# Decoder layer with gated scan, slot cross-attention and routed experts

A Trainium2 kernel in raw Bass, and a series of changes to it. Each change is traced through the code, then its result is given.

The kernel runs in consecutive blocks, each with one instruction queue per engine, and inside a block semaphores alone order the queues. The first block takes four sequences through a gated projection, a convolution and a scan, normalises the result in `res` and `x1t`, saves it to DRAM and forms the slots. A middle block iterates slot attention with a GRU over `ITERS` rounds. The last block adds the slots to the saved rows, normalises, transposes, routes the rows of each 128-row tile to their experts, accumulates them in `yg`, and stores a normalised `og`. Matrix operands that need more precision are split into a high and a low float32r part, such as `xs[0]` and `xs[1]`.

## The inputs

The reference program's inputs, by name, type and shape:

~~~text
x: float32 [4, 1024, 256]
ctx_1024: float32 [4, 64, 256]
L0_attn_W_in: float32 [512, 256]
L0_attn_conv_w: float32 [256, 1, 5]
L0_attn_conv_b: float32 [256]
L0_attn_a_param: float32 [256]
L0_attn_W_out: float32 [256, 256]
L0_attn_ln_w: float32 [256]
L0_attn_ln_b: float32 [256]
L0_xattn_Wq: float32 [256, 256]
L0_xattn_Wk: float32 [256, 256]
L0_xattn_Wv: float32 [256, 256]
L0_xattn_gru_wih: float32 [768, 256]
L0_xattn_gru_whh: float32 [768, 256]
L0_xattn_gru_bih: float32 [768]
L0_xattn_gru_bhh: float32 [768]
L0_xattn_slot_norm_w: float32 [256]
L0_xattn_input_norm_w: float32 [256]
L0_ffn_gate_w: float32 [8, 256]
L0_ffn_expert_w: float32 [8, 256, 256]
~~~

## The kernel

This version passes the check below. Parts that the changes do not touch are left out, as marked.

~~~python
from contextlib import ExitStack
import concourse.bass as bass
from concourse import mybir
ALU = mybir.AluOpType
ACT = mybir.ActivationFunctionType
F32 = mybir.dt.float32
F32R = mybir.dt.float32r
I32 = mybir.dt.int32
AX_X = mybir.AxisListType.X
P = 128
BANK = 512
EPS_LN = 1e-5
EPS_RMS = 1e-6
EPS_ATTN = 1e-6
B = 4
ITERS = 3
RSQRT_SEED = 0x5F3759DF
PASSES = ((0, 0), (1, 0), (0, 1))
def decoder_layer(nc, x, xT, ctxT, vecs, w_inT, w_outT, wq, wkT, wvT, wihT, whhT, gateT, expertT,
                  lnw, lnb, ident_in, order_in, out, x1_dram):
    TOK, D = x.shape
    M = ctxT.shape[1] // B
    T = TOK // B
    C = D // P
    J = T // BANK
    TJ = BANK // P
    NT = T // P
    G3 = wihT.shape[1]
    E = gateT.shape[1]
    K = 5
    HALO = K // 2
    V_CB, V_A, V_SN, V_IN, V_BIH, V_BHH = K, K + 1, K + 2, K + 3, K + 4, K + 7
    NV = K + 10
    STEPS = ITERS * B
    U = J * C
    SCALE = float(D) ** -0.5
# ... lines 37 to 41 left out
    def chunks(w):
        return w.rearrange("(c p) n -> p c n", p=P)
    root = ExitStack()
    with root:
        def space(stack):
            def sb(name, shape, dt=F32):
                return stack.enter_context(nc.sbuf_tensor(name, shape, dt))
            return sb
        def sem(name):
            return root.enter_context(nc.semaphore(name))
        sb = space(root)
        psum = root.enter_context(nc.psum_tensor("psum", [P, 8, BANK], F32))
# ... lines 54 to 74 left out
        RSQRT_OPS = 12
# ... lines 76 to 84 left out
        gate_mm, val_mm, gate_ev, val_ev = sem("gate_mm"), sem("val_mm"), sem("gate_ev"), sem("val_ev")
        tap_act, tap_pool, conv = sem("tap_act"), sem("tap_pool"), sem("conv")
        gated, scanned, y_hi, y_lo = sem("gated"), sem("scanned"), sem("y_hi"), sem("y_lo")
        out_mm, res_done, xb_done = sem("out_mm"), sem("res_done"), sem("xb_done")
        ln_chain, x1_ready, x1_saved = sem("ln_chain"), sem("x1_ready"), sem("x1_saved")
        x1_T, x1_ev = sem("x1_T"), sem("x1_ev")
        p1 = ExitStack()
        sb1 = space(p1)
# ... lines 93 to 109 left out
        ln2 = sb1("ln2", [P, 2, TJ])
        acol = sb1("acol", [P, C])
        spare = sb1("spare", [P, 1])
        raw_wi = res[:].rearrange("p t d -> p (t d)").rearrange("p (c n) -> p c n", c=C)
        raw_wo = x1t[:, 0:C, :]
        GB, VB, OB, TB = 0, 2, 4, 6
        TAPS = K - 2
        def is_first(b):
            return isinstance(b, int) and b == 0
        def known(k):
            return isinstance(k, int)
        with nc.Block() as block:
            @block.sync
            def _(sp):
                sp.dma_start(xF[:], xT_v[:, :, 0]).then_inc(x_in, 16)
                sp.dma_start(raw_wi, chunks(w_inT)).then_inc(w1_in, 16)
                sp.dma_start(raw_wo, chunks(w_outT)).then_inc(w1_in, 16)
                sp.dma_start(vec[:], vecs).then_inc(consts_in, 16)
                sp.dma_start(ident[:], ident_in).then_inc(consts_in, 16)
                sp.dma_start(order[:], order_in).then_inc(consts_in, 16)
                sp.dma_start(lw[:], lnw.partition_broadcast(P)).then_inc(consts_in, 16)
                sp.dma_start(lb[:], lnb.partition_broadcast(P)).then_inc(consts_in, 16)
                sp.dma_start(xt[:], x_v[:, 0]).then_inc(xt_in, 16)
                def save_block(b, j):
                    sp.wait_ge(x1_ready, J * b + j + 1)
                    sp.dma_start(x1_v[:, b, j * TJ:(j + 1) * TJ], x1t[:]).then_inc(x1_saved, 16)
                def load_fm(b):
                    sp.wait_ge(x_lo, b)
                    sp.dma_start(xF[:], xT_v[:, :, b]).then_inc(x_in, 16)
                def load_tm(b):
                    save_block(b - 1, 0)
                    save_block(b - 1, 1)
                    sp.dma_start(xt[:], x_v[:, b]).then_inc(xt_in, 16)
                load_fm(1)
                with sp.Fori(1, B - 1) as b:
                    load_fm(b + 1)
                    load_tm(b)
                load_tm(B - 1)
                save_block(B - 1, 0)
                save_block(B - 1, 1)
                sp.wait_ge(x1_saved, 16 * J * B)
            @block.scalar
            def _(act):
                def split_x(b):
                    act.wait_ge(x_in, 16 * b + 16)
                    if not is_first(b):
                        act.wait_ge(val_mm, J * C * b)
                    act.activation(xs[0][:], xF[:], ACT.Copy).then_inc(x_hi, 1)
                def values(b):
                    for c in range(C):
                        n = C * b + c
                        if not is_first(b):
                            act.wait_ge(y_lo, n - C + 1)
                            act.wait_ge(conv, TAPS * (n - C + 1))
                        for j in range(J):
                            act.wait_ge(gate_mm, J * n + j + 1)
                            act.activation(g[:, c, j * BANK:(j + 1) * BANK], psum[:, GB + j, :],
                                           ACT.Sigmoid).then_inc(gate_ev, 1)
                        for j in range(J):
                            act.wait_ge(val_mm, J * n + j + 1)
                            act.activation(val[:, c, HALO + j * BANK:HALO + (j + 1) * BANK],
                                           psum[:, VB + j, :], ACT.Copy).then_inc(val_ev, 1)
                        act.wait_ge(val_ev, J * n + J)
                        act.activation(cv[:, c, :], val[:, c, 0:T], ACT.Identity, bias=col(c, V_CB),
                                       scale=col(c, 0)).then_inc(tap_act, 1)
                        for j in range(J):
                            if not (is_first(b) and c == 0 and j == 0):
                                act.wait_ge(tap_pool, J * n + j)
                            act.activation(tap[:], val[:, c, K - 1 + j * BANK:K - 1 + (j + 1) * BANK],
                                           ACT.Copy, scale=col(c, K - 1)).then_inc(tap_act, 1)
                def split_y(b):
                    for c in range(C):
                        act.wait_ge(scanned, C * b + c + 1)
                        if not is_first(b):
                            act.wait_ge(out_mm, NT * b)
                        act.activation(ys[0][:, c, :], g[:, c, :], ACT.Copy).then_inc(y_hi, 1)
                def new_slots(b):
                    for j in range(J):
                        m = J * b + j
                        if not is_first(b):
                            act.wait_ge(s_lo, J * b)
                        for t in range(TJ):
                            i = NT * b + TJ * j + t
                            act.wait_ge(x1_T, i + 1)
                            act.activation(snew[:, j, :, t * P:(t + 1) * P],
                                           psum[:, TB + t % 2, 0:D].rearrange("p (c t) -> p c t", c=C),
                                           ACT.Copy).then_inc(x1_ev, 1)
                        act.wait_ge(x1_ev, NT * b + TJ * (j + 1))
                        act.activation(slots[0][:, :, b, j * BANK:(j + 1) * BANK], snew[:, j, :, :],
                                       ACT.Copy).then_inc(s_hi, 1)
                        if not (is_first(b) and j == 0):
                            act.wait_ge(ssum_done, m)
                        act.activation(sq[:], snew[:, j, :, :], ACT.Square).then_inc(sq_done, 1)
                act.wait_ge(w1_in, 32)
                act.activation(wi[0][:], raw_wi, ACT.Copy).then_inc(w1_hi, 1)
                act.activation(wo[0][:], raw_wo, ACT.Copy).then_inc(w1_hi, 1)
                act.wait_ge(consts_in, 80)
                act.activation(acol[:], vec[:, :, V_A], ACT.Tanh).then_inc(consts_set, 1)
                split_x(0)
                act.wait_ge(consts_set, 7)
                values(0)
                split_x(1)
                split_y(0)
                def step(b):
                    values(b)
                    if not known(b) or b + 1 < B:
                        split_x(b + 1)
                    split_y(b)
                    new_slots(b - 1)
                step(1)
                with act.Fori(2, B - 1) as b:
                    step(b)
                step(B - 1)
                new_slots(B - 1)
            @block.gpsimd
            def _(pool):
                def split_x(b):
                    pool.wait_ge(x_hi, b + 1)
                    pool.tensor_tensor(xs[1][:], xF[:], xs[0][:].bitcast(F32), ALU.subtract).then_inc(x_lo, 1)
                def values(b):
                    for c in range(C):
                        for j in range(J):
                            n = C * b + c
                            pool.wait_ge(tap_act, (J + 1) * n + 2 + j)
                            part = cv[:, c, j * BANK:(j + 1) * BANK]
                            pool.tensor_tensor(part, part, tap[:], ALU.add).then_inc(tap_pool, 1)
                    for c in range(C):
                        pool.wait_ge(conv, TAPS * (C * b + c + 1))
                        pool.tensor_tensor(cv[:, c, :], cv[:, c, :], g[:, c, :], ALU.mult).then_inc(gated, 1)
                def split_y(b):
                    for c in range(C):
                        pool.wait_ge(y_hi, C * b + c + 1)
                        pool.tensor_tensor(ys[1][:, c, :], g[:, c, :], ys[0][:, c, :].bitcast(F32),
                                           ALU.subtract).then_inc(y_lo, 1)
                def add_bias(b):
                    for j in range(J):
                        pool.wait_ge(res_done, NT * b + TJ * (j + 1))
                        part = xt[:, j * TJ:(j + 1) * TJ, :]
                        bias = lb[:].rearrange("p (a d) -> p a d", a=1).broadcast_to([P, TJ, D])
                        pool.tensor_tensor(part, part, bias, ALU.add).then_inc(xb_done, 1)
                def new_slots(b):
                    for j in range(J):
                        m = J * b + j
                        pool.wait_ge(s_hi, m + 1)
                        cols = slice(j * BANK, (j + 1) * BANK)
                        pool.tensor_tensor(slots[1][:, :, b, cols], snew[:, j, :, :],
                                           slots[0][:, :, b, cols].bitcast(F32), ALU.subtract).then_inc(s_lo, 1)
                        pool.wait_ge(sq_done, m + 1)
                        pool.tensor_tensor(rstd[:, b, cols], sq[:, 0, :], sq[:, 1, :],
                                           ALU.add).then_inc(ssum_done, 1)
                pool.memset(mean_r[:].bitcast(F32), 1.0 / D).then_inc(consts_set, 1)
                pool.memset(ones_r[:].bitcast(F32), 1.0).then_inc(consts_set, 1)
                pool.memset(val[:, :, 0:HALO], 0.0).then_inc(consts_set, 1)
                pool.memset(val[:, :, HALO + T:], 0.0).then_inc(consts_set, 1)
                pool.memset(epsc[:, 0:1], EPS_RMS).then_inc(consts_set, 1)
                pool.memset(epsc[:, 1:2], EPS_ATTN).then_inc(consts_set, 1)
                split_x(0)
                values(0)
                split_x(1)
                split_y(0)
                def step(b):
                    values(b)
                    if not known(b) or b + 1 < B:
                        split_x(b + 1)
                    add_bias(b - 1)
                    split_y(b)
                    new_slots(b - 1)
                step(1)
                with pool.Fori(2, B - 1) as b:
                    step(b)
                step(B - 1)
                add_bias(B - 1)
                new_slots(B - 1)
            @block.tensor
            def _(pe):
                def project(b):
                    pe.wait_ge(x_hi, b + 1)
                    pe.wait_ge(x_lo, b + 1)
                    for c in range(C):
                        n = C * b + c
                        for bank, done, free, at in ((GB, gate_mm, gate_ev, c * P), (VB, val_mm, val_ev, D + c * P)):
                            for j in range(J):
                                if not (is_first(b) and c == 0):
                                    pe.wait_ge(free, J * (n - 1) + j + 1)
                                todo = [(k, w, d) for k in range(C) for w, d in PASSES]
                                for i, (k, w, d) in enumerate(todo):
                                    last = pe.matmul(psum[:, bank + j, :], wi[w][:, k, at:at + P],
                                                     xs[d][:, k, j * BANK:(j + 1) * BANK],
                                                     start=i == 0, stop=i == len(todo) - 1)
                                last.then_inc(done, 1)
                def output(b):
                    pe.wait_ge(y_hi, C * b + C)
                    pe.wait_ge(y_lo, C * b + C)
                    for t in range(NT):
                        if not (is_first(b) and t < 2):
                            pe.wait_ge(res_done, NT * b + max(t - 1, 0))
                        todo = [(k, w, d) for k in range(C) for w, d in PASSES]
                        for i, (k, w, d) in enumerate(todo):
                            last = pe.matmul(psum[:, OB + t % 2, 0:D], ys[d][:, k, t * P:(t + 1) * P],
                                             wo[w][:, k, :], start=i == 0, stop=i == len(todo) - 1)
                        last.then_inc(out_mm, 1)
                    for j in range(J):
                        pe.wait_ge(x1_ready, J * b + j + 1)
                        for t in range(TJ):
                            i = TJ * j + t
                            if not (is_first(b) and i < 2):
                                pe.wait_ge(x1_ev, NT * b + max(i - 1, 0))
                            for c in range(C):
                                last = pe.transpose(psum[:, TB + t % 2, c * P:(c + 1) * P],
                                                    x1t[:, t, c * P:(c + 1) * P], ident[:])
                            last.then_inc(x1_T, 1)
                pe.wait_ge(consts_in, 80)
                pe.wait_ge(w1_hi, 2)
                pe.wait_ge(w1_lo, 2)
                project(0)
                project(1)
                output(0)
                with pe.Fori(2, B) as b:
                    project(b)
                    output(b - 1)
                output(B - 1)
            @block.vector
            def _(dve):
                def values(b):
                    for c in range(C):
                        n = C * b + c
                        dve.wait_ge(tap_pool, J * n + J)
                        for i, k in enumerate(range(1, K - 1)):
                            dve.scalar_tensor_tensor(out=cv[:, c, :], in0=val[:, c, k:k + T], scalar=col(c, k),
                                                     in1=cv[:, c, :], op0=ALU.mult, op1=ALU.add).then_inc(conv, 1)
                            if i < TAPS - 1:
                                dve.wait_ge(conv, TAPS * n + i + 1)
                    for c in range(C):
                        n = C * b + c
                        dve.wait_ge(gated, n + 1)
                        dve.tensor_tensor_scan(out=g[:, c, :], data0=acol[:, c:c + 1].broadcast_to([P, T]),
                                               data1=cv[:, c, :], initial=0.0, op0=ALU.mult,
                                               op1=ALU.add).then_inc(scanned, 1)
                def norms(b):
                    dve.wait_ge(xt_in, 16 * b + 16)
                    for j in range(J):
                        m = J * b + j
                        link = Chain(dve, ln_chain, m * (6 + 2 * RSQRT_OPS))
                        def stats():
                            for t in range(TJ):
                                last = dve.bn_stats(st6[:, t, :], res[:, t, :])
                            link(last)
                            dve.memset(spare[:], 0.0)
                            for t in range(TJ):
                                last = dve.bn_aggr(mv[:, t, :], st6[:, t, :])
                            link(last)
                            rsqrt_steps(dve, link, mv[:, :, 1], ln2[:, 0, :], ln2[:, 1, :], EPS_LN)
                        if not (is_first(b) and j == 0):
                            dve.wait_ge(x1_ready, m)
                        for t in range(TJ):
                            i = TJ * j + t
                            dve.wait_ge(out_mm, NT * b + i + 1)
                            dve.tensor_tensor(res[:, t, :], psum[:, OB + t % 2, 0:D], xt[:, i, :],
                                              ALU.add).then_inc(res_done, 1)
                        dve.wait_ge(res_done, NT * b + TJ * (j + 1))
                        stats()
                        for t in range(TJ):
                            last = dve.scalar_tensor_tensor(out=res[:, t, :], in0=res[:, t, :], scalar=mv[:, t, 0:1],
# ... lines 373 to 380 left out
                        stats()
                        if not (is_first(b) and j == 0):
                            dve.wait_ge(x1_T, TJ * m)
                            dve.wait_ge(x1_saved, 16 * m)
                        for t in range(TJ):
                            last = dve.tensor_scalar(x1t[:, t, :], res[:, t, :], mv[:, t, 0:1],
                                                     ln2[:, 0, t:t + 1], ALU.subtract, ALU.mult)
                        last.then_inc(x1_ready, 1)
                dve.wait_ge(w1_hi, 1)
                dve.tensor_tensor(wi[1][:], raw_wi, wi[0][:].bitcast(F32), ALU.subtract).then_inc(w1_lo, 1)
# ... lines 391 to 426 left out
        HG = G3 // 2
        mean_f = mean_r[:].bitcast(F32)
        with nc.Block() as block:
            @block.sync
            def _(sp):
                sp.dma_start(cx[:], chunks(ctxT)).then_inc(ctx_in, 16)
                sp.dma_start(whh_r[:], chunks(whhT)).then_inc(w2_in, 16)
                for w, src in ((wk_r, wkT), (wv_r, wvT), (wq_r, wq), (wih_r, wihT)):
                    sp.dma_start(w[:], chunks(src)).then_inc(ctx_in, 16)
            @block.scalar
            def _(act):
                act.wait_ge(ctx_in, 80)
                act.activation(cn[:], cx[:], ACT.Square).then_inc(ctx_sq, 1)
                act.wait_ge(ctx_ms, 1)
                act.activation(crs[:], psum[:, 0, 0:B * M], ACT.Ln, bias=epsc[:, 0:1]).then_inc(ctx_ln, 1)
                act.wait_ge(ctx_ln, 1)
                act.activation(crs[:], crs[:], ACT.Exp, scale=-0.5).then_inc(ctx_rs, 1)
                for c in range(C):
                    act.wait_ge(k_mm, c + 1)
                    act.activation(kT[:, c, :], psum[:, 1 + c, 0:B * M], ACT.Copy).then_inc(k_ev, 1)
                act.wait_ge(w2_in, 16)
                act.activation(wh[0][:], whh_r[:], ACT.Copy).then_inc(wh_hi, 1)
                for c in range(C):
                    act.wait_ge(fold_ev, c + 1)
                    for h in range(2):
                        act.activation(fold[0][:, c, :, h, :], fraw[:, c, :].rearrange("p (b m) -> p b m", b=B),
                                       ACT.Copy).then_inc(fold_hi, 1)
                for b in range(B):
                    for h in range(2):
                        i = 2 * b + h
                        act.wait_ge(vp_mm, i + 1)
                        act.activation(vp[0][:, b, h * HG:(h + 1) * HG], psum[:, 4 + i % 4, 0:HG],
                                       ACT.Copy).then_inc(vp_hi, 1)
# ... lines 460 to 523 left out
        score_mm, scaled, topped, exped, inverted = (
            sem("score_mm"), sem("scaled"), sem("topped"), sem("exped"), sem("inverted"))
        stack_hi, stack_lo, d_mm, d_ln, d_rd = sem("stack_hi"), sem("stack_lo"), sem("d_mm"), sem("d_ln"), sem("d_rd")
        attn_done, at_hi, at_lo = sem("attn_done"), sem("at_hi"), sem("at_lo")
        r_mm, hn_mm, xn_mm, z_mm = sem("r_mm"), sem("hn_mm"), sem("xn_mm"), sem("z_mm")
        r_act, z_act, n_act, t_dve, t2_dve = sem("r_act"), sem("z_act"), sem("n_act"), sem("t_dve"), sem("t2_dve")
        d_pool, e_dve, s_dve = sem("d_pool"), sem("e_dve"), sem("s_dve")
        ss_hi, ss_lo, ss_mm, ss_ln, rstd_done = (
            sem("ss_hi"), sem("ss_lo"), sem("ss_mm"), sem("ss_ln"), sem("rstd_done"))
        tmp = ExitStack()
        sb4 = space(tmp)
        rb, tb, nb, zb, db = (sb4(n, [P, C, BANK]) for n in ("rb", "tb", "nb", "zb", "db"))
        sc = sb4("sc", [P, T])
        stack = sb4("stack", [P, T], F32R)
        rd = sb4("rd", [P, T])
        an = sb4("an", [P, T])
        at = [sb4(f"at{i}", [P, T], F32R) for i in range(2)]
        ssp = [sb4("ss_hi_t", [P, T], F32R), sb4("ss_lo_t", [P, T], F32R)]
        sq2 = sb4("sq2", [P, J, C, BANK])
        small = sb4("small", [P, 4])
        LOW = slice(M, P)
        R_B, HN_B, XN_B, Z_B, S_B, Q_B = 0, 1, 2, 3, 4, 6
        def blk(j):
            return slice(j * BANK, (j + 1) * BANK)
        with nc.Block() as block:
            @block.tensor
            def _(pe):
                def scores(k, b):
                    pe.wait_ge(s_hi, J * k + J)
                    pe.wait_ge(s_lo, J * k + J)
                    if not (known(k) and k == 0):
                        pe.wait_ge(d_ln, k)
                    for j in range(J):
# ... lines 557 to 566 left out
                def mean_squares(f):
                    pe.wait_ge(ss_lo, f + 1)
                    if not (known(f) and f == 0):
                        pe.wait_ge(ss_ln, f)
                    for j in range(J):
# ... lines 572 to 575 left out
                def unit(k, b, q):
                    j, c = q // C, q % C
                    u = U * k + q
                    first = known(k) and k == 0 and q == 0
                    def hidden(gate):
                        return [(wh[w][:, i, gate * D + c * P:gate * D + (c + 1) * P], slots[d][:, i, b, blk(j)])
# ... lines 582 to 606 left out
                def step(k, b):
                    if not known(k) or k + 1 < STEPS:
                        scores(k + 1, (b + 1) % B)
                    unit(k, b, 0)
                    unit(k, b, 1)
                    if not known(k) or k + 1 < STEPS:
                        sums(k + 1)
                    unit(k, b, 2)
                    if not known(k) or k + 3 < STEPS:
                        mean_squares(k + 3)
                    unit(k, b, 3)
# ... lines 618 to 672 left out
                def step(k, b):
                    last = known(k) and k + 1 >= STEPS
                    r_gate(k, 0)
                    if not last:
                        exponentials(k + 1)
                    if not known(k) or k + 2 < STEPS:
                        rms(k + 2, (b + 2) % B)
                    nz_gates(k, 0)
                    if not known(k) or k + 3 < STEPS:
                        split_sums(k + 3, (b + 3) % B)
                    r_gate(k, 1)
                    nz_gates(k, 1)
                    if not last:
                        normaliser(k + 1)
                    r_gate(k, 2)
                    if not last:
                        attention_hi(k + 1, b + 1)
                    nz_gates(k, 2)
                    r_gate(k, 3)
                    finish(k, b, 0)
                    nz_gates(k, 3)
                    finish(k, b, 1)
# ... lines 695 to 729 left out
                def step(k, b):
                    for q in range(U):
                        difference(k, b, q)
                    for j in range(J):
                        finish(k, b, j)
# ... lines 735 to 742 left out
            def _(dve):
# ... lines 744 to 789 left out
                def step(k, b):
                    last = known(k) and k + 1 >= STEPS
                    if not last:
                        tops(k + 1, (b + 1) % B)
                    candidate(k, 0)
                    if not last:
                        weights(k + 1)
                    mix(k, 0)
                    if not known(k) or k + 3 < STEPS:
                        split_sums(k + 3, (b + 3) % B)
                    candidate(k, 1)
                    mix(k, 1)
                    if not last:
                        attention(k + 1)
                    candidate(k, 2)
                    if not last:
                        attention_lo(k + 1, b + 1)
                    mix(k, 2)
                    candidate(k, 3)
                    mix(k, 3)
# ... lines 810 to 815 left out
                for b in range(B):
                    step(b, b)
                with dve.Fori(1, ITERS - 1) as it:
                    for b in range(B):
                        step(B * it + b, b)
                for b in range(B):
                    step(B * (ITERS - 1) + b, b)
        tmp.close()
        p2.close()
        w3_in, w3_hi, w3_lo = sem("w3_in"), sem("w3_hi"), sem("w3_lo")
        x1_in3, u_done, u_T, w_done, front_chain, back_chain, x2_done = (
            sem("x1_in3"), sem("u_done"), sem("u_T"), sem("w_done"), sem("front_chain"), sem("back_chain"),
            sem("x2_done"))
        x2_T, x2_hi, x2_lo, g_mm, route, e_mm = (
            sem("x2_T"), sem("x2_hi"), sem("x2_lo"), sem("g_mm"), sem("route"), sem("e_mm"))
        acc, out_ready, out_saved = sem("acc"), sem("out_ready"), sem("out_saved")
        p3 = ExitStack()
        sb5 = space(p3)
        ew = [sb5(f"w_expert{i}", [P, C, E * D], F32R) for i in range(2)]
        gw = [sb5(f"w_gate{i}", [P, C, E], F32R) for i in range(2)]
        ew_raw = sb5("w_expert_raw", [P, C, E * D])
        gw_raw = sb5("w_gate_raw", [P, C, E])
        x1g = sb5("x1_group", [P, 2, TJ, D])
        ub = sb5("slots_group", [P, 2, C, BANK])
        wg = sb5("residual_group", [P, TJ, D])
        x2g = sb5("x2_group", [P, 2, TJ, D])
        x2s = [sb5(f"x2_fm{i}", [P, 2, C, P], F32R) for i in range(2)]
        yg = sb5("y_group", [P, TJ, D])
        og = sb5("out_group", [P, 2, TJ, D])
        st3 = sb5("st3", [P, TJ, 6])
        mv3 = sb5("mv3", [P, TJ, 2])
# ... lines 847 to 850 left out
        EP = E * D // BANK
        LN3_OPS = 2 + RSQRT_OPS
        T1, T2, EB = 0, 2, 4
        def group(b, j):
            if j + 1 < J:
                return b, j + 1
            return None if known(b) and b + 1 == B else (b + 1, 0)
        def nexttile(b, j, t):
            if t + 1 < TJ:
                return b, j, t + 1
            g_ = group(b, j)
            return g_ and (*g_, 0)
        def per_sequence(eng, step):
            step(0)
            with eng.Fori(1, B - 1) as b:
                step(b)
            step(B - 1)
        with nc.Block() as block:
            @block.sync
            def _(sp):
                def load(b, j):
                    sp.dma_start(x1g[:, j], x1_v[:, b, j * TJ:(j + 1) * TJ]).then_inc(x1_in3, 16)
                load(0, 0)
                sp.dma_start(gw_raw[:], chunks(gateT)).then_inc(w3_in, 16)
                sp.dma_start(ew_raw[:], chunks(expertT)).then_inc(w3_in, 16)
                def step(b):
                    for j in range(J):
                        i = J * b + j
                        g_ = group(b, j)
                        if g_:
                            sp.wait_ge(x1_in3, 16 * i + 16)
                            if not (known(b) and i == 0):
                                sp.wait_ge(w_done, TJ * i)
                            load(*g_)
                        sp.wait_ge(out_ready, i + 1)
                        sp.dma_start(out_v[:, b, j * TJ:(j + 1) * TJ], og[:, j]).then_inc(out_saved, 16)
                for b in range(B):
                    step(b)
                sp.wait_ge(out_saved, 16 * J * B)
            @block.gpsimd
            def _(pool):
                def step(b):
                    for j in range(J):
                        i = J * b + j
                        if not (known(b) and b == 0):
                            pool.wait_ge(u_T, TJ * (i - 1))
                        pool.tensor_tensor(ub[:, j], slots[0][:, :, b, blk(j)].bitcast(F32),
                                           slots[1][:, :, b, blk(j)].bitcast(F32), ALU.add).then_inc(u_done, 1)
                per_sequence(pool, step)
            @block.scalar
            def _(act):
                def split(b, j, t):
                    n = TJ * (J * b + j) + t
                    act.wait_ge(x2_T, n + 1)
                    if not (known(n) and n < 2):
                        act.wait_ge(e_mm, EP * (n - 1))
                    act.activation(x2s[0][:, t % 2], psum[:, T2 + t % 2, 0:D].rearrange("p (c t) -> p c t", c=C),
                                   ACT.Copy).then_inc(x2_hi, 1)
                act.wait_ge(w3_in, 32)
                act.activation(gw[0][:], gw_raw[:], ACT.Copy).then_inc(w3_hi, 1)
                act.activation(ew[0][:], ew_raw[:], ACT.Copy).then_inc(w3_hi, 1)
                split(0, 0, 0)
                def step(b):
                    for j in range(J):
                        for t in range(TJ):
                            nxt = nexttile(b, j, t)
                            if nxt:
                                split(*nxt)
                per_sequence(act, step)
            @block.tensor
            def _(pe):
                def slots_T(b, j, t):
                    i = J * b + j
                    n = TJ * i + t
                    if t == 0:
                        pe.wait_ge(u_done, i + 1)
                    if not (known(n) and n < 2):
                        pe.wait_ge(w_done, n - 1)
                    for c in range(C):
                        last = pe.transpose(psum[:, T1 + t % 2, c * P:(c + 1) * P], ub[:, j, c, t * P:(t + 1) * P],
                                            ident[:])
                    last.then_inc(u_T, 1)
                def x2_transpose(b, j, t):
                    i = J * b + j
                    n = TJ * i + t
                    if t == 0:
                        pe.wait_ge(x2_done, i + 1)
                    if not (known(n) and n < 2):
                        pe.wait_ge(x2_lo, n - 1)
# ... lines 940 to 952 left out
                def expert(b, j, t, pairs):
                    n = TJ * (J * b + j) + t
                    for p in pairs:
                        if not (known(n) and n == 0):
                            pe.wait_ge(acc, E * (n - 1) + 2 * p + 2)
                        todo = [(c, w, d) for c in range(C) for w, d in PASSES]
                        for i, (c, w, d) in enumerate(todo):
# ... lines 960 to 968 left out
                def step(b):
                    for j in range(J):
                        nxt = group(b, j)
                        for t in range(TJ):
                            if nxt and t < 2:
                                slots_T(*nxt, 2 * t)
                                slots_T(*nxt, 2 * t + 1)
                            tile = nexttile(b, j, t)
                            if tile:
                                x2_transpose(*tile)
                            expert(b, j, t, range(EP // 2))
                            if tile:
                                gate(*tile)
                            expert(b, j, t, range(EP // 2, EP))
                per_sequence(pe, step)
            @block.vector
            def _(dve):
                def residual(b, j, t):
                    i = J * b + j
                    n = TJ * i + t
                    if t == 0:
                        dve.wait_ge(x1_in3, 16 * i + 16)
                        if not (known(i) and i == 0):
                            dve.wait_ge(x2_done, i)
                    dve.wait_ge(u_T, n + 1)
                    dve.tensor_tensor(wg[:, t, :], psum[:, T1 + t % 2, 0:D], x1g[:, j, t, :],
                                      ALU.add).then_inc(w_done, 1)
                def statistics(link, src):
                    for t in range(TJ):
                        last = dve.bn_stats(st3[:, t, :], src[:, t, :])
                    link(last)
# ... lines 1000 to 1004 left out
                def front_statistics(b, j):
                    i = J * b + j
                    dve.wait_ge(w_done, TJ * i + TJ)
                    statistics(Chain(dve, front_chain, LN3_OPS * i), wg)
                def front_x2(b, j):
                    i = J * b + j
                    for t in range(TJ):
                        last = dve.tensor_scalar(x2g[:, j, t, :], wg[:, t, :], mv3[:, t, 0:1], ln3[:, 0, t:t + 1],
                                                 ALU.subtract, ALU.mult)
                    last.then_inc(x2_done, 1)
                def split(b, j, t):
                    n = TJ * (J * b + j) + t
# ... lines 1017 to 1019 left out
                def choose(b, j, t):
                    n = TJ * (J * b + j) + t
                    link = Chain(dve, route, 4 * n)
                    s, v = sel[:, t % 2], mx[:, t % 2]
                    scores = psum[:, T2 + t % 2, D:D + E]
                    dve.wait_ge(g_mm, n + 1)
                    link(dve.reduce_max(v[:, 0:1], scores, AX_X))
                    link(dve.scalar_tensor_tensor(out=s[:, 0, :], in0=scores, scalar=v[:, 0:1], in1=order[:],
                                                  op0=ALU.is_ge, op1=ALU.mult))
                    link(dve.reduce_max(v[:, 1:2], s[:, 0, :], AX_X))
                    link(dve.tensor_scalar(s[:, 1, :], s[:, 0, :], v[:, 1:2], None, ALU.is_equal))
                def combine(b, j, t, experts):
                    n = TJ * (J * b + j) + t
                    if t == 0 and 0 in experts and not (known(n) and n == 0):
                        dve.wait_ge(out_ready, J * b + j)
                    for e in experts:
                        dve.wait_ge(e_mm, EP * n + e // 2 + 1)
                        if e:
                            dve.wait_ge(acc, E * n + e)
                        dve.scalar_tensor_tensor(
                            out=yg[:, t, :], in0=psum[:, EB + e // 2, (e % 2) * D:(e % 2 + 1) * D],
                            scalar=sel[:, t % 2, 1, e:e + 1], in1=yg[:, t, :] if e else x2g[:, j, t, :],
                            op0=ALU.mult, op1=ALU.add).then_inc(acc, 1)
                def back(b, j):
                    i = J * b + j
                    dve.wait_ge(acc, E * TJ * (i + 1))
                    statistics(Chain(dve, back_chain, LN3_OPS * i), yg)
                    if not (known(b) and b == 0):
                        dve.wait_ge(out_saved, 16 * (i - 1))
                    for t in range(TJ):
                        last = dve.tensor_scalar(og[:, j, t, :], yg[:, t, :], mv3[:, t, 0:1], ln3[:, 0, t:t + 1],
                                                 ALU.subtract, ALU.mult)
                    last.then_inc(out_ready, 1)
                dve.wait_ge(w3_hi, 1)
                dve.tensor_tensor(gw[1][:], gw_raw[:], gw[0][:].bitcast(F32), ALU.subtract).then_inc(w3_lo, 1)
                dve.wait_ge(w3_hi, 2)
                dve.tensor_tensor(ew[1][:], ew_raw[:], ew[0][:].bitcast(F32), ALU.subtract).then_inc(w3_lo, 1)
                for t in range(TJ):
# ... lines 1058 to 1062 left out
                def step(b):
                    for j in range(J):
                        nxt = group(b, j)
                        for t in range(TJ):
                            if nxt and t < 2:
                                residual(*nxt, 2 * t)
                                residual(*nxt, 2 * t + 1)
                            if nxt and t == 2:
                                front_statistics(*nxt)
                                front_x2(*nxt)
                            tile = nexttile(b, j, t)
                            if tile:
                                split(*tile)
                            combine(b, j, t, range(E // 2))
                            if tile:
                                choose(*tile)
                            combine(b, j, t, range(E // 2, E))
                        back(b, j)
                per_sequence(dve, step)
        p3.close()
_NAMES = ['x', 'xT', 'ctxT', 'vecs', 'w_inT', 'w_outT', 'wq', 'wkT', 'wvT', 'wihT', 'whhT', 'gateT', 'expertT',
          'lnw', 'lnb', 'ident', 'order']
def kernel(x, ctx_1024, L0_attn_W_in, L0_attn_conv_w, L0_attn_conv_b, L0_attn_a_param, L0_attn_W_out, L0_attn_ln_w,
           L0_attn_ln_b, L0_xattn_Wq, L0_xattn_Wk, L0_xattn_Wv, L0_xattn_gru_wih, L0_xattn_gru_whh,
           L0_xattn_gru_bih, L0_xattn_gru_bhh, L0_xattn_slot_norm_w, L0_xattn_input_norm_w, L0_ffn_gate_w,
           L0_ffn_expert_w):
    import numpy as np
    import concourse.bacc as bacc
    from concourse import mybir
    from concourse.bass_utils import run_bass_kernel_spmd
# ... lines 1093 to 1095 left out
    vecs = np.concatenate(
# ... lines 1097 to 1099 left out
        axis=1).reshape(2, 128, -1).transpose(1, 0, 2)
    experts = np.asarray(L0_ffn_expert_w)
    n_exp = experts.shape[0]
    arrays = {
        'x': rows, 'xT': rows.T, 'ctxT': ctx_.reshape(-1, d).T, 'vecs': vecs,
# ... lines 1105 to 1107 left out
        'gateT': np.asarray(L0_ffn_gate_w).T,
        'expertT': experts.transpose(2, 0, 1).reshape(d, -1),
        'lnw': np.asarray(L0_attn_ln_w), 'lnb': np.asarray(L0_attn_ln_b),
        'ident': np.eye(128, dtype=np.float32),
        'order': np.tile(np.arange(n_exp, 0, -1, dtype=np.float32), (128, 1)),
# ... lines 1113 to 1115 left out
    for name in _NAMES:
        a = np.ascontiguousarray(arrays[name])
        maps[f"in_{name}"] = a
        args.append(nc.dram_tensor(f"in_{name}", a.shape, mybir.dt.from_np(a.dtype), kind="ExternalInput").ap())
    out = nc.dram_tensor("out_0", rows.shape, mybir.dt.float32, kind="ExternalOutput").ap()
    x1 = nc.dram_tensor("x1_scratch", rows.shape, mybir.dt.float32, kind="Internal").ap()
# ... lines 1122 to 1125 left out
~~~

## The check

Each version is built for the chip and then run in the instruction-level simulator with its race detector on. The run must end, and the outputs must be finite and agree with the reference within bounds. A version can fail by a data race (a PSUM bank conflict among them), a semaphore race, a deadlock, NaN or inf, wrong values, a read of memory that it has not written, or a refusal by the build. The simulator fills memory that was never written with NaN and refuses most reads of bytes that still belong to an earlier tile.

## Change 1, to the kernel above

~~~diff
--- before.py
+++ after.py
@@ -116,8 +116,6 @@
         TAPS = K - 2
         def is_first(b):
             return isinstance(b, int) and b == 0
-        def known(k):
-            return isinstance(k, int)
         with nc.Block() as block:
             @block.sync
             def _(sp):
@@ -133,18 +131,15 @@
                 def save_block(b, j):
                     sp.wait_ge(x1_ready, J * b + j + 1)
                     sp.dma_start(x1_v[:, b, j * TJ:(j + 1) * TJ], x1t[:]).then_inc(x1_saved, 16)
-                def load_fm(b):
+                def load(b):
                     sp.wait_ge(x_lo, b)
                     sp.dma_start(xF[:], xT_v[:, :, b]).then_inc(x_in, 16)
-                def load_tm(b):
                     save_block(b - 1, 0)
                     save_block(b - 1, 1)
                     sp.dma_start(xt[:], x_v[:, b]).then_inc(xt_in, 16)
-                load_fm(1)
-                with sp.Fori(1, B - 1) as b:
-                    load_fm(b + 1)
-                    load_tm(b)
-                load_tm(B - 1)
+                load(1)
+                with sp.Fori(2, B) as b:
+                    load(b)
                 save_block(B - 1, 0)
                 save_block(B - 1, 1)
                 sp.wait_ge(x1_saved, 16 * J * B)
@@ -208,18 +203,15 @@
                 split_x(0)
                 act.wait_ge(consts_set, 7)
                 values(0)
-                split_x(1)
                 split_y(0)
                 def step(b):
+                    split_x(b)
                     values(b)
-                    if not known(b) or b + 1 < B:
-                        split_x(b + 1)
                     split_y(b)
                     new_slots(b - 1)
                 step(1)
-                with act.Fori(2, B - 1) as b:
+                with act.Fori(2, B) as b:
                     step(b)
-                step(B - 1)
                 new_slots(B - 1)
             @block.gpsimd
             def _(pool):
@@ -265,19 +257,16 @@
                 pool.memset(epsc[:, 1:2], EPS_ATTN).then_inc(consts_set, 1)
                 split_x(0)
                 values(0)
-                split_x(1)
                 split_y(0)
                 def step(b):
+                    split_x(b)
                     values(b)
-                    if not known(b) or b + 1 < B:
-                        split_x(b + 1)
                     add_bias(b - 1)
                     split_y(b)
                     new_slots(b - 1)
                 step(1)
-                with pool.Fori(2, B - 1) as b:
+                with pool.Fori(2, B) as b:
                     step(b)
-                step(B - 1)
                 add_bias(B - 1)
                 new_slots(B - 1)
             @block.tensor
@@ -543,6 +532,8 @@
         small = sb4("small", [P, 4])
         LOW = slice(M, P)
         R_B, HN_B, XN_B, Z_B, S_B, Q_B = 0, 1, 2, 3, 4, 6
+        def known(k):
+            return isinstance(k, int)
         def blk(j):
             return slice(j * BANK, (j + 1) * BANK)
         with nc.Block() as block:
@@ -1030,8 +1021,6 @@
                     link(dve.tensor_scalar(s[:, 1, :], s[:, 0, :], v[:, 1:2], None, ALU.is_equal))
                 def combine(b, j, t, experts):
                     n = TJ * (J * b + j) + t
-                    if t == 0 and 0 in experts and not (known(n) and n == 0):
-                        dve.wait_ge(out_ready, J * b + j)
                     for e in experts:
                         dve.wait_ge(e_mm, EP * n + e // 2 + 1)
                         if e:
~~~

The change stops splitting and loading each sequence's `xF` one step ahead in the first block, moves `known` to a later definition, and drops the `out_ready` wait at the start of `combine`. Two things are to be checked: whether the reordered `split_x` and `load` calls leave no cycle of waits among the queues, and whether `back` has finished reading `yg` before the next group's `combine` overwrites it.

`load(b)` waits for `x_lo` at `b`, requests `xF` for sequence `b`, and only then calls `save_block(b - 1, 0)` and `save_block(b - 1, 1)`. Those need `x1_ready` from `norms(b - 1)`, fed by `output(b - 1)`, which follows `project(b)`, which needs `split_x(b)`, whose `xF` is already requested. Every wait points backwards, so no circle closes.

`back` reads `yg` in four `tensor_scalar` instructions, reported only by `last.then_inc(out_ready, 1)`. With J = 2 and B = 4 the groups run 0 to 7. Up to group 6, `residual` for the next group waits on `x1_in3` before `combine`, and sync issued that load after the previous group's `sp.wait_ge(out_ready, i + 1)`, so the reads are over.

In group 7 `group` returns `None` and no `residual` runs. `combine` writes `yg[:, 0, :]` behind `e_mm`; `expert`'s printed `acc` wait counts combines issued before `back` of group 6. Nothing orders the write after those reads. The Trainium skill's VectorE page finds that one intervening operation removes a stale same-engine read after a write; here a write follows reads and at least three operations intervene, yet the check still requires a semaphore order.

Verdict: it fails with a data race.

Result: the version failed with a data race.

~~~text
RaceCondition: Single-core race (core 0)
WRITE(y_group) without proper synchronization with prior op READ(y_group) which is DVE instruction #1608, but this WRITE is only synchronized with DVE instructions through #1607.
Prior Instruction I-8237 : DVE TensorScalarPtr wait:S[out_saved]>=80 out=[dt.float32@out_group_set:[[2048, 128], [1, 256]]] in=[dt.float32@y_group_set:[[1024, 128], [1, 256]], dt.float32@mv3_set:[[8, 128], [1, 1]], dt.float32@ln3_set:[[8, 128], [1, 1]]] op0=AluOpType.subtract reverse0=False op1=AluOpType.mult reverse1=False apply_transpose=False is_tensor_scalar_addr=False is_scalar_tensor_tensor=False is_tensor_tensor_scan=False negate_second_output=False 
[cut]
~~~

## Change 2, to the kernel above

~~~diff
--- before.py
+++ after.py
@@ -1028,11 +1028,9 @@
                                                   op0=ALU.is_ge, op1=ALU.mult))
                     link(dve.reduce_max(v[:, 1:2], s[:, 0, :], AX_X))
                     link(dve.tensor_scalar(s[:, 1, :], s[:, 0, :], v[:, 1:2], None, ALU.is_equal))
-                def combine(b, j, t, experts):
+                def combine(b, j, t):
                     n = TJ * (J * b + j) + t
-                    if t == 0 and 0 in experts and not (known(n) and n == 0):
-                        dve.wait_ge(out_ready, J * b + j)
-                    for e in experts:
+                    for e in range(E):
                         dve.wait_ge(e_mm, EP * n + e // 2 + 1)
                         if e:
                             dve.wait_ge(acc, E * n + e)
@@ -1073,10 +1071,8 @@
                             tile = nexttile(b, j, t)
                             if tile:
                                 split(*tile)
-                            combine(b, j, t, range(E // 2))
-                            if tile:
                                 choose(*tile)
-                            combine(b, j, t, range(E // 2, E))
+                            combine(b, j, t)
                         back(b, j)
                 per_sequence(dve, step)
         p3.close()
~~~

The change runs `choose` for the next tile before a single, unsplit `combine` of the current tile, and drops the `out_ready` wait from `combine`. Two things are to be checked: whether `g_mm` for the next tile can arrive before any `combine` of the current tile has run, and whether `choose`'s chain orders `back`'s reads of `yg` before `combine` writes it.

The tensor queue issues `expert(b, j, t, range(EP // 2))`, then `gate(*tile)`, then the other half. `expert` for tile n waits for `acc` at `E * (n - 1) + 2 * p + 2`, a count of combines of tile n - 1, which the vector queue issued earlier. `gate` is therefore reached without any `combine` of tile n, and `choose` gets `g_mm` at n + 2. The `acc` wait of the second half of `expert` also counts combines of tile n - 1, so every `e_mm` count that `combine` needs arrives.

After `back`, the vector queue starts the next group at t = 0, where `nexttile` always returns a tile, in the last group too. `choose` therefore runs before `combine` there. Its first `link` must wait for `reduce_max`, since the next instruction takes `v[:, 0:1]` as its scalar and no other line orders them. The Trainium skill's PSUM page states that VectorE's queue is strict FIFO, and `reduce_max` stands behind `back`'s four `tensor_scalar` reads of `yg`. The writes of `yg`, and those of `sel`, come after that wait.

Verdict: it passes the check.

Result: the version passed the check.

## Change 3, to the kernel above

~~~diff
--- before.py
+++ after.py
@@ -823,8 +823,9 @@
         tmp.close()
         p2.close()
         w3_in, w3_hi, w3_lo = sem("w3_in"), sem("w3_hi"), sem("w3_lo")
-        x1_in3, u_done, u_T, w_done, front_chain, back_chain, x2_done = (
-            sem("x1_in3"), sem("u_done"), sem("u_T"), sem("w_done"), sem("front_chain"), sem("back_chain"),
+        x1_in3 = [sem(f"x1_in3_{j}") for j in range(J)]
+        u_done, u_T, w_done, front_chain, back_chain, x2_done = (
+            sem("u_done"), sem("u_T"), sem("w_done"), sem("front_chain"), sem("back_chain"),
             sem("x2_done"))
         x2_T, x2_hi, x2_lo, g_mm, route, e_mm = (
             sem("x2_T"), sem("x2_hi"), sem("x2_lo"), sem("g_mm"), sem("route"), sem("e_mm"))
@@ -869,19 +870,17 @@
             @block.sync
             def _(sp):
                 def load(b, j):
-                    sp.dma_start(x1g[:, j], x1_v[:, b, j * TJ:(j + 1) * TJ]).then_inc(x1_in3, 16)
+                    sp.dma_start(x1g[:, j], x1_v[:, b, j * TJ:(j + 1) * TJ]).then_inc(x1_in3[j], 16)
                 load(0, 0)
+                load(0, 1)
                 sp.dma_start(gw_raw[:], chunks(gateT)).then_inc(w3_in, 16)
                 sp.dma_start(ew_raw[:], chunks(expertT)).then_inc(w3_in, 16)
                 def step(b):
                     for j in range(J):
                         i = J * b + j
-                        g_ = group(b, j)
-                        if g_:
-                            sp.wait_ge(x1_in3, 16 * i + 16)
-                            if not (known(b) and i == 0):
-                                sp.wait_ge(w_done, TJ * i)
-                            load(*g_)
+                        if b + 1 < B:
+                            sp.wait_ge(w_done, TJ * (i + 1))
+                            load(b + 1, j)
                         sp.wait_ge(out_ready, i + 1)
                         sp.dma_start(out_v[:, b, j * TJ:(j + 1) * TJ], og[:, j]).then_inc(out_saved, 16)
                 for b in range(B):
@@ -987,7 +986,7 @@
                     i = J * b + j
                     n = TJ * i + t
                     if t == 0:
-                        dve.wait_ge(x1_in3, 16 * i + 16)
+                        dve.wait_ge(x1_in3[j], 16 * b + 16)
                         if not (known(i) and i == 0):
                             dve.wait_ge(x2_done, i)
                     dve.wait_ge(u_T, n + 1)
~~~

The change gives each half of `x1g` its own `x1_in3` semaphore, loads both halves at the start, and refills a half for the next sequence after a `w_done` wait. Two things are to be checked: whether `w_done` at `TJ * (i + 1)` covers every read of the half being refilled, and whether `x1_in3[j]` reaches `16 * b + 16` only once the load `residual` needs has landed.

`residual` reads `x1g[:, j, t, :]` and raises `w_done` once per tile, so `TJ * (i + 1)` counts all four tiles of groups 0 to i, and the refilled half has been read. `load(b + 1, j)` follows a `residual` that itself waited for `16 * b + 16`, so each `x1_in3[j]` has one load in flight. Both places hold.

The third place is `out_saved`, shared by all stores. `back` of group i waits for `16 * (i - 1)`, meant as stores 0 to i - 2. The Trainium skill's DMA page says a completion increment lands after every earlier write of its engine, and that two DMAs in flight on one semaphore can fill each other's count. Through group 6, `residual` for group i + 1 has waited on a load issued in round i - 1, behind store i - 2.

Group 7 has no `residual`, and its own load was issued in round 5 ahead of store 5. Stores 5 and 6 can be in flight together, so store 6's increments can pass the wait while store 5 still reads `og[:, 1]`, which `back` overwrites.

Verdict: it fails with a semaphore race.

Result: the version failed with a semaphore race.

~~~text
SemaphoreRace: DVE (I-8376) waits for semaphore $202 out_saved >= 96, which can be met by SP (I-5294) (incremented it to 96) and also by SP (I-5296) (incremented it to 112): on hardware the wait may pass after either.
~~~

## Change 4, to the kernel above

~~~diff
--- before.py
+++ after.py
@@ -116,8 +116,6 @@
         TAPS = K - 2
         def is_first(b):
             return isinstance(b, int) and b == 0
-        def known(k):
-            return isinstance(k, int)
         with nc.Block() as block:
             @block.sync
             def _(sp):
@@ -208,18 +206,15 @@
                 split_x(0)
                 act.wait_ge(consts_set, 7)
                 values(0)
-                split_x(1)
                 split_y(0)
                 def step(b):
+                    split_x(b)
                     values(b)
-                    if not known(b) or b + 1 < B:
-                        split_x(b + 1)
                     split_y(b)
                     new_slots(b - 1)
                 step(1)
-                with act.Fori(2, B - 1) as b:
+                with act.Fori(2, B) as b:
                     step(b)
-                step(B - 1)
                 new_slots(B - 1)
             @block.gpsimd
             def _(pool):
@@ -265,19 +260,16 @@
                 pool.memset(epsc[:, 1:2], EPS_ATTN).then_inc(consts_set, 1)
                 split_x(0)
                 values(0)
-                split_x(1)
                 split_y(0)
                 def step(b):
+                    split_x(b)
                     values(b)
-                    if not known(b) or b + 1 < B:
-                        split_x(b + 1)
                     add_bias(b - 1)
                     split_y(b)
                     new_slots(b - 1)
                 step(1)
-                with pool.Fori(2, B - 1) as b:
+                with pool.Fori(2, B) as b:
                     step(b)
-                step(B - 1)
                 add_bias(B - 1)
                 new_slots(B - 1)
             @block.tensor
@@ -543,6 +535,8 @@
         small = sb4("small", [P, 4])
         LOW = slice(M, P)
         R_B, HN_B, XN_B, Z_B, S_B, Q_B = 0, 1, 2, 3, 4, 6
+        def known(k):
+            return isinstance(k, int)
         def blk(j):
             return slice(j * BANK, (j + 1) * BANK)
         with nc.Block() as block:
@@ -1030,8 +1024,6 @@
                     link(dve.tensor_scalar(s[:, 1, :], s[:, 0, :], v[:, 1:2], None, ALU.is_equal))
                 def combine(b, j, t, experts):
                     n = TJ * (J * b + j) + t
-                    if t == 0 and 0 in experts and not (known(n) and n == 0):
-                        dve.wait_ge(out_ready, J * b + j)
                     for e in experts:
                         dve.wait_ge(e_mm, EP * n + e // 2 + 1)
                         if e:
~~~

The change moves `split_x(b)` to the start of each scalar and gpsimd step while sync keeps its early `load_fm`, and drops the `out_ready` wait from `combine`. Two things are to be checked: whether `yg` is no longer being read by `back` when the next group's `combine` writes it, and whether `load_fm(b + 1)`, waiting on `x_lo` ahead of `load_tm(b)`, can always proceed.

The four `tensor_scalar` instructions of `back` read `yg`, and `last.then_inc(out_ready, 1)` is their only report. In groups 0 to 6 the next `combine` is preceded by `residual(*nxt, 2 * t)`, which waits on `x1_in3`; sync requested that load after waiting for the previous group's `out_ready`. In group 7, with b = 3 and j = 1, `group` gives `None`, so that path is gone. `combine` at t = 0 then writes `yg[:, 0, :]` behind `e_mm`, and the printed `acc` wait of `expert` counts combines issued ahead of `back` of group 6. The write has no order against the reads. At least three Vector instructions lie between on a FIFO queue, but the check still requires a semaphore order.

`load_fm(b + 1)` needs `x_lo` at b + 1, from gpsimd's `split_x(b)` at the start of step b. Ahead of that stands `new_slots(b - 2)`, fed by `output(b - 2)`, which precedes `project(b)`, and by saves in `load_tm(b - 1)`, which sync has already passed. Loading proceeds, and the run reaches the unordered write of `yg`.

Verdict: it fails with a data race.

Result: the version failed with a data race.

~~~text
RaceCondition: Single-core race (core 0)
WRITE(y_group) without proper synchronization with prior op READ(y_group) which is DVE instruction #1608, but this WRITE is only synchronized with DVE instructions through #1607.
Prior Instruction I-8239 : DVE TensorScalarPtr wait:S[out_saved]>=80 out=[dt.float32@out_group_set:[[2048, 128], [1, 256]]] in=[dt.float32@y_group_set:[[1024, 128], [1, 256]], dt.float32@mv3_set:[[8, 128], [1, 1]], dt.float32@ln3_set:[[8, 128], [1, 1]]] op0=AluOpType.subtract reverse0=False op1=AluOpType.mult reverse1=False apply_transpose=False is_tensor_scalar_addr=False is_scalar_tensor_tensor=False is_tensor_tensor_scan=False negate_second_output=False 
[cut]
~~~

## Change 5, on top of change 2

~~~diff
--- before.py
+++ after.py
@@ -116,8 +116,6 @@
         TAPS = K - 2
         def is_first(b):
             return isinstance(b, int) and b == 0
-        def known(k):
-            return isinstance(k, int)
         with nc.Block() as block:
             @block.sync
             def _(sp):
@@ -133,18 +131,12 @@
                 def save_block(b, j):
                     sp.wait_ge(x1_ready, J * b + j + 1)
                     sp.dma_start(x1_v[:, b, j * TJ:(j + 1) * TJ], x1t[:]).then_inc(x1_saved, 16)
-                def load_fm(b):
+                with sp.Fori(1, B) as b:
                     sp.wait_ge(x_lo, b)
                     sp.dma_start(xF[:], xT_v[:, :, b]).then_inc(x_in, 16)
-                def load_tm(b):
                     save_block(b - 1, 0)
                     save_block(b - 1, 1)
                     sp.dma_start(xt[:], x_v[:, b]).then_inc(xt_in, 16)
-                load_fm(1)
-                with sp.Fori(1, B - 1) as b:
-                    load_fm(b + 1)
-                    load_tm(b)
-                load_tm(B - 1)
                 save_block(B - 1, 0)
                 save_block(B - 1, 1)
                 sp.wait_ge(x1_saved, 16 * J * B)
@@ -208,18 +200,12 @@
                 split_x(0)
                 act.wait_ge(consts_set, 7)
                 values(0)
-                split_x(1)
                 split_y(0)
-                def step(b):
+                with act.Fori(1, B) as b:
+                    split_x(b)
                     values(b)
-                    if not known(b) or b + 1 < B:
-                        split_x(b + 1)
                     split_y(b)
                     new_slots(b - 1)
-                step(1)
-                with act.Fori(2, B - 1) as b:
-                    step(b)
-                step(B - 1)
                 new_slots(B - 1)
             @block.gpsimd
             def _(pool):
@@ -265,19 +251,13 @@
                 pool.memset(epsc[:, 1:2], EPS_ATTN).then_inc(consts_set, 1)
                 split_x(0)
                 values(0)
-                split_x(1)
                 split_y(0)
-                def step(b):
+                with pool.Fori(1, B) as b:
+                    split_x(b)
                     values(b)
-                    if not known(b) or b + 1 < B:
-                        split_x(b + 1)
                     add_bias(b - 1)
                     split_y(b)
                     new_slots(b - 1)
-                step(1)
-                with pool.Fori(2, B - 1) as b:
-                    step(b)
-                step(B - 1)
                 add_bias(B - 1)
                 new_slots(B - 1)
             @block.tensor
@@ -322,9 +302,7 @@
                 pe.wait_ge(w1_hi, 2)
                 pe.wait_ge(w1_lo, 2)
                 project(0)
-                project(1)
-                output(0)
-                with pe.Fori(2, B) as b:
+                with pe.Fori(1, B) as b:
                     project(b)
                     output(b - 1)
                 output(B - 1)
@@ -359,8 +337,6 @@
                                 last = dve.bn_aggr(mv[:, t, :], st6[:, t, :])
                             link(last)
                             rsqrt_steps(dve, link, mv[:, :, 1], ln2[:, 0, :], ln2[:, 1, :], EPS_LN)
-                        if not (is_first(b) and j == 0):
-                            dve.wait_ge(x1_ready, m)
                         for t in range(TJ):
                             i = TJ * j + t
                             dve.wait_ge(out_mm, NT * b + i + 1)
@@ -543,6 +519,8 @@
         small = sb4("small", [P, 4])
         LOW = slice(M, P)
         R_B, HN_B, XN_B, Z_B, S_B, Q_B = 0, 1, 2, 3, 4, 6
+        def known(k):
+            return isinstance(k, int)
         def blk(j):
             return slice(j * BANK, (j + 1) * BANK)
         with nc.Block() as block:
~~~

The change folds the peeled steps of the first block's sync, scalar, gpsimd and tensor queues into loops from 1 to `B`, with `split_x(b)` opening each scalar and gpsimd step, and drops the `x1_ready` wait in `norms`. Two things are to be checked: whether the waits now emitted for sequence 0 through a symbolic `b - 1` have correct thresholds, and whether `res` is fully read by the previous half's `x1t` writes before `norms` overwrites it.

`is_first` is false for a symbolic `b - 1`, so sequence 0 now gets the waits it used to skip. In the loop's first pass, where the argument is 0, they are `s_lo` at `J * b` = 0, `ssum_done` at m = 0, `res_done` at 0 for t below 2, and `x1_ev` at 0 for i below 2. Each passes at once. Sync requests `xF` for sequence b before it saves sequence b - 1, so `split_x(b)` is served.

In `norms`, four `tensor_scalar` instructions read `res` into `x1t`, and only the last raises `x1_ready`; the last `link` lies before them. The next half's `tensor_tensor` rewrites `res[:, 0, :]`. For j = 0 of a later sequence its `out_mm` wait suffices, because `output(b)` follows `pe.wait_ge(x1_ready, J * b + j + 1)` of `output(b - 1)`.

For j = 1 the wait is `out_mm` at NT * b + 5. That matmul's own wait is for `res_done` at NT * b + 3, adds of half 0, and the `x1_ready` waits come after t = 7. So at b = 0, j = 1 nothing orders the write after the reads. Three instructions intervene on a FIFO queue, but the check still requires a semaphore order.

Verdict: it fails with a data race.

Result: the version failed with a data race.

~~~text
RaceCondition: Single-core race (core 0)
WRITE(res) without proper synchronization with prior op READ(res) which is DVE instruction #73, but this WRITE is only synchronized with DVE instructions through #72.
Prior Instruction I-908 : DVE TensorScalarPtr wait:S[ln_chain]>=30 out=[dt.float32@x1_tm_set:[[1024, 128], [1, 256]]] in=[dt.float32@res_set:[[1024, 128], [1, 256]], dt.float32@mv_set:[[8, 128], [1, 1]], dt.float32@ln2_set:[[8, 128], [1, 1]]] op0=AluOpType.subtract reverse0=False op1=AluOpType.mult reverse1=False apply_transpose=False is_tensor_scalar_addr=False is_scalar_tensor_tensor=False is_tensor_tensor_scan=False negate_second_output=False 
[cut]
~~~

## Change 6, to the kernel above

~~~diff
--- before.py
+++ after.py
@@ -265,12 +265,10 @@
                 pool.memset(epsc[:, 1:2], EPS_ATTN).then_inc(consts_set, 1)
                 split_x(0)
                 values(0)
-                split_x(1)
                 split_y(0)
                 def step(b):
+                    split_x(b)
                     values(b)
-                    if not known(b) or b + 1 < B:
-                        split_x(b + 1)
                     add_bias(b - 1)
                     split_y(b)
                     new_slots(b - 1)
~~~

The change moves only gpsimd's `split_x(b)` to the start of its own step, while scalar and sync still run one sequence ahead. Two things are to be checked: whether `xF` and `xs[0]` keep a sequence's data until gpsimd's later `split_x` has read them, and whether the later `x_lo` increments leave no cycle among sync's `load_fm`, the tensor queue's `project` and gpsimd's step.

Gpsimd's `split_x(b)` reads `xF` and `xs[0]`, then raises `x_lo` to b + 1. `load_fm(b + 1)` waits for exactly that count before it overwrites `xF`. Scalar overwrites `xs[0]` for sequence b + 1 only after that load's `x_in`, hence after gpsimd's read, and its `val_mm` wait covers `project(b)`. `xs[1]` is safe too: `x_hi` at b + 1 follows scalar's `val_mm` wait at `J * C * b`, when `project(b - 1)` has read it.

`project(b)` needs `x_lo` at b + 1, so gpsimd must first finish step b - 1 through `new_slots(b - 2)`. That needs `output(b - 2)`, which the tensor queue issues before `project(b)`; for b = 1 no `new_slots` stands ahead, just the work on sequence 0 up to `split_y(0)`. The saves that `output(b - 2)` depends on are in `load_tm(b - 1)`, which sync runs before `load_fm(b + 1)`. Scalar has already raised `x_hi` to b + 1 in its step b - 1, from an `xF` whose load waited for gpsimd's `split_x(b - 1)`. The opening call and steps 1 to 3 bring `x_lo` to 4, which `project(3)` needs. No circle remains.

Verdict: it passes the check.

Result: the version passed the check.

## Change 7, on top of change 2

~~~diff
--- before.py
+++ after.py
@@ -116,8 +116,6 @@
         TAPS = K - 2
         def is_first(b):
             return isinstance(b, int) and b == 0
-        def known(k):
-            return isinstance(k, int)
         with nc.Block() as block:
             @block.sync
             def _(sp):
@@ -133,18 +131,15 @@
                 def save_block(b, j):
                     sp.wait_ge(x1_ready, J * b + j + 1)
                     sp.dma_start(x1_v[:, b, j * TJ:(j + 1) * TJ], x1t[:]).then_inc(x1_saved, 16)
-                def load_fm(b):
+                def load(b):
                     sp.wait_ge(x_lo, b)
                     sp.dma_start(xF[:], xT_v[:, :, b]).then_inc(x_in, 16)
-                def load_tm(b):
                     save_block(b - 1, 0)
                     save_block(b - 1, 1)
                     sp.dma_start(xt[:], x_v[:, b]).then_inc(xt_in, 16)
-                load_fm(1)
-                with sp.Fori(1, B - 1) as b:
-                    load_fm(b + 1)
-                    load_tm(b)
-                load_tm(B - 1)
+                load(1)
+                with sp.Fori(2, B) as b:
+                    load(b)
                 save_block(B - 1, 0)
                 save_block(B - 1, 1)
                 sp.wait_ge(x1_saved, 16 * J * B)
@@ -208,18 +203,15 @@
                 split_x(0)
                 act.wait_ge(consts_set, 7)
                 values(0)
-                split_x(1)
                 split_y(0)
                 def step(b):
+                    split_x(b)
                     values(b)
-                    if not known(b) or b + 1 < B:
-                        split_x(b + 1)
                     split_y(b)
                     new_slots(b - 1)
                 step(1)
-                with act.Fori(2, B - 1) as b:
+                with act.Fori(2, B) as b:
                     step(b)
-                step(B - 1)
                 new_slots(B - 1)
             @block.gpsimd
             def _(pool):
@@ -265,19 +257,16 @@
                 pool.memset(epsc[:, 1:2], EPS_ATTN).then_inc(consts_set, 1)
                 split_x(0)
                 values(0)
-                split_x(1)
                 split_y(0)
                 def step(b):
+                    split_x(b)
                     values(b)
-                    if not known(b) or b + 1 < B:
-                        split_x(b + 1)
                     add_bias(b - 1)
                     split_y(b)
                     new_slots(b - 1)
                 step(1)
-                with pool.Fori(2, B - 1) as b:
+                with pool.Fori(2, B) as b:
                     step(b)
-                step(B - 1)
                 add_bias(B - 1)
                 new_slots(B - 1)
             @block.tensor
@@ -354,13 +343,10 @@
                             for t in range(TJ):
                                 last = dve.bn_stats(st6[:, t, :], res[:, t, :])
                             link(last)
-                            dve.memset(spare[:], 0.0)
                             for t in range(TJ):
                                 last = dve.bn_aggr(mv[:, t, :], st6[:, t, :])
                             link(last)
                             rsqrt_steps(dve, link, mv[:, :, 1], ln2[:, 0, :], ln2[:, 1, :], EPS_LN)
-                        if not (is_first(b) and j == 0):
-                            dve.wait_ge(x1_ready, m)
                         for t in range(TJ):
                             i = TJ * j + t
                             dve.wait_ge(out_mm, NT * b + i + 1)
@@ -543,6 +529,8 @@
         small = sb4("small", [P, 4])
         LOW = slice(M, P)
         R_B, HN_B, XN_B, Z_B, S_B, Q_B = 0, 1, 2, 3, 4, 6
+        def known(k):
+            return isinstance(k, int)
         def blk(j):
             return slice(j * BANK, (j + 1) * BANK)
         with nc.Block() as block:
~~~

The change stops working on `xF` one sequence ahead in the sync, scalar and gpsimd queues, and removes the `spare` memset and the `x1_ready` wait from `norms`. Two things are to be checked: whether `link` alone orders `bn_stats`' writes of `st6` before `bn_aggr` reads them, and whether the `tensor_scalar` reads of `res` are complete before the next half's `tensor_tensor` writes it.

Four `bn_stats` write `st6`, `link(last)` takes the fourth, and four `bn_aggr` read `st6`. The removed `dve.memset(spare[:], 0.0)` writes only `spare`, which no printed line reads, and raises no semaphore. The order came from `link`, which must wait: in `choose` it alone stands between `reduce_max` and the instruction that takes `v` as a scalar. The other three `bn_stats` precede the fourth on a strict FIFO queue. `st6` stays ordered.

The `x1t` writes of a half are four `tensor_scalar` reads of `res`, issued after the last `link`; only `last.then_inc(x1_ready, 1)` reports them. The next half starts with `tensor_tensor` into `res[:, 0, :]`, now behind `out_mm` alone.

For b = 0, j = 1 that count is 5. The tensor queue's matmul for t = 4 waits for `res_done` at 3, three adds from the start of half 0, and `output` reaches its `x1_ready` waits only after t = 7. The count can stand at 5 long before half 0 is normalised, so the write has no order against the reads. Three instructions lie between, but the check still requires a semaphore order.

Verdict: it fails with a data race.

Result: the version failed with a data race.

~~~text
RaceCondition: Single-core race (core 0)
WRITE(res) without proper synchronization with prior op READ(res) which is DVE instruction #71, but this WRITE is only synchronized with DVE instructions through #70.
Prior Instruction I-1145 : DVE TensorScalarPtr wait:S[ln_chain]>=30 out=[dt.float32@x1_tm_set:[[1024, 128], [1, 256]]] in=[dt.float32@res_set:[[1024, 128], [1, 256]], dt.float32@mv_set:[[8, 128], [1, 1]], dt.float32@ln2_set:[[8, 128], [1, 1]]] op0=AluOpType.subtract reverse0=False op1=AluOpType.mult reverse1=False apply_transpose=False is_tensor_scalar_addr=False is_scalar_tensor_tensor=False is_tensor_tensor_scan=False negate_second_output=False 
[cut]
~~~
